# A change to a kernel

A Trainium2 kernel in Tile for eight cores. Each change is traced through the code before it is run; then its result is given, and at the end why.

## The inputs

From the reference program:

~~~python
kernel_name = 'mk_conv_preact_d2_conv_nhwc512_r4_dd1042'
_drawn_inputs = setup_float32
def setup_float32(seed: int=0):
    np.random.seed(seed)
    _w = jnp.asarray
    def _rec_inputs():
        import jax
        import jax.numpy as jnp
        _gk = jax.random.key(0)
        x = -0.0002091 + 1 * jax.random.normal(jax.random.fold_in(_gk, 1), (16, 28, 28, 128), jnp.float32)
        return x
    x = _rec_inputs()
    def _L0_conv_setup():
        import jax, jax.numpy as jnp
        import numpy as np
        from jax import lax
        NUM_GROUPS = 32
        key = jax.random.key(0)
        kx, kw = jax.random.split(key)
        B, H, Wd, Cin = (16, 28, 28, 128)
        filters = 128
        x = jax.random.normal(kx, (B, H, Wd, Cin), dtype=jnp.float32)
        W = jax.random.normal(kw, (3, 3, Cin // NUM_GROUPS, filters), dtype=jnp.float32) * 0.05
        return {'x': x, 'W': W}
    _L0_conv_all = _L0_conv_setup()
    _L0_conv_in = {k: v for k, v in _L0_conv_all.items() if k in ('W',)}
    del _L0_conv_all
    def _L1_conv_setup():
        import jax, jax.numpy as jnp
        import numpy as np
        DIM = 128
        HEADS = 16
        HEAD_DIM = DIM // HEADS
        K = 7
        R = (K - 1) // 2
        SCALE = HEAD_DIM ** (-0.5)
        key = jax.random.key(0)
        k0, k1, k2, k3 = jax.random.split(key, 4)
        x = jax.random.normal(k0, (8, 56, 56, DIM), jnp.float32)
        w_qkv = jax.random.normal(k1, (DIM, 3 * DIM), jnp.float32) * 0.02
        b_qkv = jnp.zeros((3 * DIM,), jnp.float32)
        rpb = jax.random.normal(k2, (HEADS, 2 * K - 1, 2 * K - 1), jnp.float32) * 0.02
        w_proj = jax.random.normal(k3, (DIM, DIM), jnp.float32) * 0.02
        b_proj = jnp.zeros((DIM,), jnp.float32)
        return {'x': x, 'w_qkv': w_qkv, 'b_qkv': b_qkv, 'rpb': rpb, 'w_proj': w_proj, 'b_proj': b_proj}
    _L1_conv_all = _L1_conv_setup()
    _L1_conv_in = {k: v for k, v in _L1_conv_all.items() if k in ('w_qkv', 'b_qkv', 'rpb', 'w_proj', 'b_proj')}
    del _L1_conv_all
    return {'x': x, 'L0_conv_W': _L0_conv_in['W'], 'L1_conv_w_qkv': _L1_conv_in['w_qkv'], 'L1_conv_b_qkv': _L1_conv_in['b_qkv'], 'L1_conv_rpb': _L1_conv_in['rpb'], 'L1_conv_w_proj': _L1_conv_in['w_proj'], 'L1_conv_b_proj': _L1_conv_in['b_proj']}
def setup_float32(seed=0):
    import zlib
    import numpy as np
    out = dict(_drawn_inputs(seed))
    spreads = {'L1_conv_b_qkv': (0.0, 0.416), 'L1_conv_b_proj': (0.0, 0.1)}
    factors = {'L1_conv_w_qkv': 8.0, 'L1_conv_rpb': 8.0, 'L1_conv_w_proj': 2.697}
    for name, (base, spread) in spreads.items():
        noise = np.random.default_rng([zlib.crc32(name.encode()), seed]).standard_normal(out[name].shape)
        drawn = base * np.exp(spread * noise) if base else spread * noise
        out[name] = jnp.asarray(drawn.astype(out[name].dtype))
    for name, factor in factors.items():
        out[name] = (out[name] * factor).astype(out[name].dtype)
    return out
def setup_inputs():
    return {k: jnp.asarray(v).astype(jnp.bfloat16) for k, v in setup_float32(0).items()}
~~~

## The kernel

This version passes the check below.

~~~python
import numpy as np
import ml_dtypes
import concourse.bass as bass
import concourse.tile as tile
from concourse import mybir
from concourse.libnrt import (
    TRN2_NUM_CORES_PER_NODE,
    PhysicalAddress,
    get_dma_mask_from_physical,
    logical_to_physical_core_id,
)
BF = mybir.dt.bfloat16
F32 = mybir.dt.float32
ACT = mybir.ActivationFunctionType
OP = mybir.AluOpType
SCALE = 8.0 ** -0.5
IOFF = 44
IW = 200
NK = 121
BANDS = [(0, 8, 0, 0), (8, 4, 5, 1), (12, 4, 9, 1), (16, 4, 13, 1), (20, 8, 17, 2)]
NQ = [8, 4, 8]
SLOTS = [
    [(0, 0)],
    [(0, 1), (0, 2)],
    [(0, 4)],
    [(0, 3), (1, 0)],
    [(1, 1), (1, 2), (1, 3), (2, 1)],
    [(1, 4), (2, 0)],
    [(2, 4), (3, 0)],
    [(2, 2), (2, 3), (3, 1), (3, 2)],
    [(3, 4), (4, 1)],
    [(4, 0)],
    [(4, 2), (4, 3)],
    [(4, 4)],
    [(3, 3)],
]
BLOCKS = [(0, 8), (8, 13)]
PIECES = [(0, 448), (448, 336)]
def input_shard_spec():
    return {"x": (("core_a", "core_b", "hbm"), None, None, None)}
def _start(t, q):
    return max(0, q - 3) if t == 0 else (q if t == 1 else min(q, 4))
def _shift(t, q):
    return 6 - q if t == 0 else 3 - q
def _consts():
    c = np.zeros((128, 0), np.float32)
    where = {}
    def put(name, a):
        nonlocal c
        full = np.zeros((128, a.shape[1]), np.float32)
        full[: a.shape[0]] = a
        where[name] = (c.shape[1], a.shape[1])
        c = np.concatenate([c, full], axis=1)
    p = np.arange(128)
    put("ident", np.eye(128))
    put("blk", (p[:, None] // 4 == p[None, :] // 4).astype(np.float32))
    put("rep", (np.arange(4)[:, None] == p[None, :] % 4).astype(np.float32))
    ts = np.zeros((117, 11, 99))
    for sh in range(-4, 7):
        for m in range(99):
            b = m % 11 + sh
            if 0 <= b < 13:
                ts[m // 11 * 13 + b, sh + 4, m] = 1
    put("ts", ts.reshape(117, 1089))
    cm = np.zeros((99, 20))
    kc = np.arange(99) % 11
    off = 0
    for t in range(3):
        for q in range(NQ[t]):
            s = _start(t, q)
            cm[:, off] = (kc >= s) & (kc < s + 7)
            off += 1
    put("cm", cm)
    for lo in range(7):
        base = 0 if lo < 3 else (2 if lo < 5 else 4)
        m = np.zeros((99, IW))
        for r in range(99):
            dh = r // 11 + base
            if lo <= dh <= lo + 6:
                m[r, r + IOFF] = 1
        put(f"i{lo}", m)
    put("qm", ((p[:, None] // 8) % 8 == np.arange(8)[None, :]).astype(np.float32))
    for q in (64, 32, 16):
        put(f"mk{q}", (np.arange(16)[None, :] % (128 // q) == p[:, None] // q).astype(np.float32))
        put(f"is{q}", (p[:, None] % q == np.arange(q)[None, :]).astype(np.float32))
    return c.astype(ml_dtypes.bfloat16), where
def kernel(tc, ins, outs):
    nc = tc.nc
    x, W = ins["x"], ins["L0_conv_W"]
    wqkv, bqkv = ins["L1_conv_w_qkv"], ins["L1_conv_b_qkv"]
    rpb, wproj, bproj = ins["L1_conv_rpb"], ins["L1_conv_w_proj"], ins["L1_conv_b_proj"]
    out = outs[0]
    carr, where = _consts()
    cdram = nc.inline_tensor(carr, name="ctab")
    gdram = nc.inline_tensor(
        (np.equal.outer(np.arange(128) // 4, np.arange(128) // 4) * 0.25).astype(np.float32), name="gtab"
    )
    with (
        tc.tile_pool(name="const", bufs=1) as cp,
        tc.tile_pool(name="work", bufs=2) as wp,
        tc.tile_pool(name="pp", bufs=6) as pp,
        tc.tile_pool(name="psS", bufs=2, space=bass.MemoryType.PSUM) as psS,
        tc.tile_pool(name="psO", bufs=2, space=bass.MemoryType.PSUM) as psO,
        tc.tile_pool(name="psW", bufs=2, space=bass.MemoryType.PSUM) as psW,
    ):
        land = cp.tile([112, 8, 14 * 128], BF, name="land")
        res = cp.tile([112, 14 * 128], BF, name="res")
        nconst = carr.shape[1]
        ct = cp.tile([128, nconst], BF, name="ct")
        def C(name, rows=128):
            o, n = where[name]
            return ct[0:rows, o : o + n]
        e1, e2, e3 = where["ts"][0], where["i0"][0], where["qm"][0]
        xt = []
        for i in range(2):
            xt.append(cp.tile([112, 7, 128], BF, name=f"xt{i}"))
        rp = cp.tile([16, 169], BF, name="rp")
        gm = cp.tile([128, 128], F32, name="gm")
        w4 = cp.tile([4, 9, 128], BF, name="w4")
        wq = cp.tile([128, 384], BF, name="wq")
        wpj = cp.tile([128, 128], BF, name="wpj")
        bq = cp.tile([128, 3], BF, name="bq")
        bp = cp.tile([128, 1], BF, name="bp")
        def ldx(i):
            nc.sync.dma_start(
                out=xt[i][:], in_=x[i].rearrange("h w c -> (h w) c").rearrange("(p k) c -> p k c", k=7)
            )
        nc.scalar.dma_start(out=ct[:, 0:e1], in_=cdram[:, 0:e1])
        ldx(0)
        nc.scalar.dma_start(out=w4[:], in_=W.rearrange("a b i o -> i (a b) o"))
        nc.sync.dma_start(out=gm[:], in_=gdram[:, :])
        nc.gpsimd.dma_start(out=rp[:], in_=rpb.rearrange("n a b -> n (a b)"))
        ldx(1)
        nc.scalar.dma_start(out=ct[:, e1:e2], in_=cdram[:, e1:e2])
        nc.sync.dma_start(out=wq[:], in_=wqkv[:, :])
        nc.sync.dma_start(out=ct[:, e2:e3], in_=cdram[:, e2:e3])
        nc.sync.dma_start(out=bq[:], in_=bqkv.rearrange("(a p) -> p a", p=128))
        nc.sync.dma_start(out=ct[:, e3:], in_=cdram[:, e3:])
        nc.sync.dma_start(out=wpj[:], in_=wproj[:, :])
        nc.sync.dma_start(out=bp[:], in_=bproj.rearrange("(p a) -> p a", a=1))
        xnp, vm = [], []
        for i in range(2):
            xnp.append(cp.tile([128, 30, 30], BF, name=f"xnp{i}"))
            vm.append([cp.tile([128, 5, 8, 17], BF, name=f"vm{i}{r}") for r in range(5)])
        mhalf = cp.tile([128, 1], F32, name="mhalf")
        warm = cp.tile([128, 512], BF, name="warm")
        nc.vector.memset(warm[:], 0)
        nc.gpsimd.memset(mhalf[:], -0.5)
        def zero_xnp(i):
            nc.gpsimd.memset(xnp[i][:].rearrange("p a b -> p (a b)").bitcast(mybir.dt.uint32), 0)
        def fill_pads(i):
            for r in range(5):
                nc.gpsimd.memset(vm[i][r][:, :, :, 16:17], 1.0)
            nc.gpsimd.memset(kT[i][:, :, 308:316], 0)
            nc.gpsimd.memset(xs[i][:, :, 308:316], 0)
        def heat(n):
            pz = psS.tile([128, 2, 512], F32, name="pz", tag="S")
            for u in range(n):
                nc.tensor.matmul(pz[:, u % 2, :], warm[:, 0:128], warm[:], start=True, stop=True)
        wd = cp.tile([128, 9, 128], BF, name="wd")
        pwt = []
        def wd_spread():
            pw = psS.tile([128, 2, 512], F32, name="pw", tag="S")
            pwt.extend([pw[:, 0, 0:384], pw[:, 1, 0:384]])
            pw = psO.tile([128, 384], F32, name="pw2", tag="O")
            pwt.append(pw[:])
            for a in range(3):
                nc.tensor.matmul(pwt[a], C("rep", 4), w4[:, 3 * a : 3 * a + 3, :], start=True, stop=True)
        def wd_mask(a):
            src, eng = pwt[a].rearrange("p (t c) -> p t c", c=128), nc.vector
            if a == 2:
                ws = wp.tile([128, 3, 128], BF, name="ws")
                nc.scalar.copy(ws[:], src)
                src, eng = ws[:], nc.gpsimd
            eng.tensor_tensor(
                wd[:, 3 * a : 3 * a + 3, :], src, C("blk").unsqueeze(1).broadcast_to([128, 3, 128]), OP.mult
            )
        bqs = cp.tile([128, 3], F32, name="bqs")
        def make_bq():
            nc.vector.tensor_scalar(bqs[:, 0:1], bq[:, 0:1], SCALE, None, OP.mult)
            nc.vector.tensor_copy(bqs[:, 1:3], bq[:, 1:3])
        tT = []
        coff = [0, 8 * 16, 12 * 16]
        qoff = [0, 8, 12]
        rT = cp.tile([128, 48], BF, name="rT")
        te = cp.tile([128, 11, 3, 16], BF, name="te")
        def make_rT():
            pt = psO.tile([128, 3, 16], BF, name="rtp", tag="O")
            for k, b in enumerate((0, 2, 4)):
                nc.tensor.transpose(pt[0:117, k, :], rp[:, 13 * b : 13 * b + 117], C("ident", 16)[:, 0:16])
            nc.scalar.copy(rT[0:117, :], pt[0:117].rearrange("p k n -> p (k n)"))
        def shift_T():
            pt = psS.tile([128, 2, 512], F32, name="ttp", tag="S")
            for u in range(11):
                s = 99 * (10 - u)
                nc.tensor.matmul(
                    pt[0:99, u // 6, 48 * (u % 6) : 48 * (u % 6) + 48],
                    C("ts", 117)[:, s : s + 99],
                    rT[0:117, :],
                    start=True,
                    stop=True,
                )
            for h, n in ((0, 6), (1, 5)):
                nc.scalar.activation(
                    te[0:99, 6 * h : 6 * h + n].rearrange("p u k n -> p (u k n)"), pt[0:99, h, 0 : 48 * n], ACT.Exp
                )
        def mask_T():
            tt = cp.tile([128, 3, 320], BF, name="tT")
            for t in range(3):
                nq = NQ[t]
                u0 = 0 if t == 0 else 3
                for k in range(3):
                    nc.vector.tensor_tensor(
                        tt[0:99, k, coff[t] : coff[t] + 16 * nq].rearrange("p (n q) -> p n q", q=nq),
                        te[0:99, u0 : u0 + nq, k, :].rearrange("p u n -> p n u"),
                        C("cm", 99)[:, qoff[t] : qoff[t] + nq].unsqueeze(1).broadcast_to([99, 16, nq]),
                        OP.mult,
                    )
            tT.extend(tt[:, k] for k in range(3))
        ET = {}
        def build_E(rt, t):
            nr, nq = NQ[rt], NQ[t]
            q = nr * nq
            w = 64 * nq
            ps = psS.tile([128, 2, 512], F32, name="es", tag="S")
            for r in range(nr):
                dsh = _shift(rt, r)
                lo = _start(rt, r) + dsh
                k = 0 if lo < 3 else (1 if lo < 5 else 2)
                s = IOFF + 11 * (dsh - 2 * k)
                l = C(f"i{lo}", 99)[:, s : s + 128]
                o = ps[:, r // 4, 0:w].rearrange("p (h q) -> p h q", q=4 * nq)[
                    :, :, r % 4 * nq : r % 4 * nq + nq
                ]
                nc.tensor.matmul(o, l, tT[k][0:99, coff[t] : coff[t] + 16 * nq], start=True, stop=True)
            e = cp.tile([128, 16, q], BF, name=f"E{rt}{t}")
            nc.scalar.copy(
                e[0:NK].rearrange("p h (a q) -> p a h q", q=4 * nq),
                ps[0:NK, 0 : nr // 4, 0:w].rearrange("p a (h q) -> p a h q", q=4 * nq),
            )
            ET[rt, t] = e
        gst = {}
        def stats(key, parts):
            st = wp.tile([128, 2, 6], F32, name="st")
            for h in range(2):
                nc.vector.bn_stats(st[:, h, :], parts[h])
            gst[key] = st
        def moments(key):
            st = gst[key]
            mv = wp.tile([128, 2], F32, name="mv")
            nc.vector.bn_aggr(mv[:], st[:].rearrange("p a b -> p (a b)"))
            nc.vector.scalar_tensor_tensor(mv[:, 1:2], mv[:, 0:1], mv[:, 0:1], mv[:, 1:2], OP.mult, OP.add)
            gst[key] = mv
        def group(key, pool=psW, tag="w"):
            pg = pool.tile([128, 2], F32, name="pg", tag=tag)
            nc.tensor.matmul(pg[:], gm[:], gst[key][:], start=True, stop=True)
            gst[key] = pg
        def invstd(key):
            pg = gst[key]
            gs = wp.tile([128, 2], F32, name="gs")
            nc.vector.tensor_copy(gs[:], pg[:])
            sq = wp.tile([128, 1], F32, name="sq")
            nc.vector.tensor_tensor(sq[:], gs[:, 0:1], gs[:, 0:1], OP.mult)
            ve = wp.tile([128, 1], F32, name="ve")
            nc.vector.scalar_tensor_tensor(ve[:], gs[:, 1:2], 1e-5, sq[:], OP.add, OP.subtract)
            rs = wp.tile([128, 1], F32, name="rs")
            nc.gpsimd.tensor_tensor(rs[:], ve[:], mhalf[:], OP.pow)
            gst[key] = (gs, rs)
        xb = [cp.tile([128, 784], BF, name=f"xb{i}") for i in range(2)]
        xT, x1, kT, qb, at, xs, wn = [], [], [], [], [], [], []
        for i in range(2):
            xT.append(cp.tile([128, 784], BF, name=f"xT{i}"))
            x1.append(cp.tile([128, 784], BF, name=f"x1{i}"))
            kT.append(cp.tile([128, 5, 316], BF, name=f"kT{i}"))
            xs.append(cp.tile([128, 5, 316], BF, name=f"xs{i}"))
            qb.append(cp.tile([128, 8, 28, 28], BF, name=f"qb{i}"))
            at.append(cp.tile([128, 28, 28], BF, name=f"at{i}"))
            wn.append(cp.tile([128, 384], BF, name=f"wn{i}"))
        ptt = {}
        def load_T(i):
            pt = psW.tile([128, 7, 112], BF, name="xtp", tag="w")
            for k in range(7):
                nc.tensor.transpose(pt[:, k, :], xt[i][:, k, :], C("ident", 112)[:, 0:112])
            ptt[i] = pt
        def stats1(i):
            flat = ptt[i][:].rearrange("c k p -> c (k p)")
            stats((0, i), [flat[:, 0:392], flat[:, 392:784]])
            nc.scalar.copy(xT[i][:].rearrange("c (p k) -> c k p", k=7), ptt[i][:])
        def norm1(i):
            gs, rs = gst[0, i]
            nc.vector.tensor_scalar(
                xnp[i][:, 1:29, 1:29],
                xT[i][:].rearrange("c (h w) -> c h w", w=28),
                gs[:, 0:1],
                rs[:],
                OP.subtract,
                OP.mult,
            )
        pct = {}
        def conv(i, h, hook=None):
            pool, tag = (psW, "w") if i == 0 else (psO, "O")
            pc = pool.tile([128, 14, 28], F32, name="pc", tag=tag)
            pct[i, h] = pc
            for t in range(9):
                if t == 5 and hook:
                    hook()
                kh, kw = divmod(t, 3)
                nc.tensor.matmul(
                    pc[:],
                    wd[:, t, :],
                    xnp[i][:, 14 * h + kh : 14 * h + kh + 14, kw : kw + 28],
                    start=(t == 0),
                    stop=(t == 8),
                )
        def resid1(i, h):
            sl = slice(392 * h, 392 * h + 392)
            nc.vector.tensor_tensor(x1[i][:, sl], pct[i, h][:].rearrange("c a b -> c (a b)"), xT[i][:, sl], OP.add)
            if h == 0:
                gst[1, i] = wp.tile([128, 2, 6], F32, name="st")
            nc.vector.bn_stats(gst[1, i][:, h, :], x1[i][:, sl])
        def strips(i, eng, cols=range(5)):
            v = x1[i][:].rearrange("c (h w) -> c h w", w=28)
            for c in cols:
                eng.tensor_copy(xs[i][:, c, 0:308].rearrange("c (a b) -> c a b", b=11), v[:, :, BANDS[c][2] : BANDS[c][2] + 11])
        bqf = [cp.tile([128, 1], F32, name=f"bqf{i}") for i in range(2)]
        mh = [cp.tile([128, 2], BF, name=f"mh{i}") for i in range(2)]
        def wscale(i):
            gs, rs = gst[1, i]
            nc.vector.tensor_scalar(wn[i][:], wq[:], rs[:], None, OP.mult)
            nc.vector.tensor_copy(mh[i][:, 0:1], gs[:, 0:1])
            nc.vector.tensor_tensor(mh[i][:, 1:2], gs[:, 0:1], mh[i][:, 0:1], OP.subtract)
        def qbias(i):
            pb = psW.tile([128, 2], F32, name="pb", tag="w")
            for a, c in ((0, 0), (1, 256)):
                for u in range(2):
                    nc.tensor.matmul(
                        pb[:, a : a + 1], wn[i][:, c : c + 128], mh[i][:, u : u + 1], start=(u == 0), stop=(u == 1)
                    )
            nc.vector.scalar_tensor_tensor(bqf[i][:], pb[:, 0:1], -SCALE, bqs[:, 0:1], OP.mult, OP.add)
            bv = wp.tile([128, 1], BF, name="bv")
            nc.vector.tensor_tensor(bv[:], bqs[:, 2:3], pb[:, 1:2], OP.subtract)
            gst["bv", i] = bv
        def make_bcol(i):
            pb = psW.tile([128, 1], F32, name="pbr", tag="w")
            nc.tensor.matmul(pb[:], wpj[:], gst["bv", i][:], start=True, stop=True)
            bc = wp.tile([128, 1], F32, name="bc")
            nc.vector.tensor_tensor(bc[:], pb[:], bp[:], OP.add)
            nc.scalar.activation(xb[i][:], x1[i][:], ACT.Identity, bias=bc[:])
        def kproj(i, cols=range(5), dve=False):
            for c in cols:
                pk = psW.tile([128, 308], F32, name="pk", tag="w")
                nc.tensor.matmul(
                    pk[:], wn[i][:, 128:256], xs[i][:, c, 0:308], start=True, stop=True
                )
                (nc.vector.tensor_copy if dve else nc.scalar.copy)(kT[i][:, c, 0:308], pk[:])
        qTt = {}
        def qproj(i, h):
            if h == 0:
                qTt[i] = wp.tile([128, 784], BF, name="qT")
            pq = psW.tile([128, 392], F32, name="pq", tag="w")
            sl = slice(392 * h, 392 * h + 392)
            nc.tensor.matmul(pq[:], wn[i][:, 0:128], x1[i][:, sl], start=True, stop=True)
            nc.scalar.activation(qTt[i][:, sl], pq[:], ACT.Identity, bias=bqf[i][:], scale=SCALE)
        def qexpand(i, r0, r1, ns=range(8)):
            sl = slice(28 * r0, 28 * r1)
            for n in ns:
                nc.vector.tensor_scalar(
                    qb[i][:, n].rearrange("c a b -> c (a b)")[:, sl],
                    qTt[i][:, sl],
                    C("qm")[:, n : n + 1],
                    None,
                    OP.mult,
                )
        def vproj(i, r, dve=False):
            kr = BANDS[r][2]
            for cs in ((0, 1, 2), (3, 4)):
                n = len(cs)
                pv = psW.tile([128, 4, 128], F32, name="pv", tag="w")
                for u, c in enumerate(cs):
                    nc.tensor.matmul(
                        pv[:, u, :],
                        xs[i][:, c, 11 * kr : 11 * kr + 128],
                        wn[i][:, 256:384],
                        start=True,
                        stop=True,
                    )
                dst = vm[i][r][0:NK, cs[0] : cs[0] + n, :, 0:16]
                src = pv[0:NK, 0:n, :].rearrange("p t (a d) -> p t a d", d=16)
                (nc.vector.tensor_copy if dve else nc.scalar.copy)(dst, src)
        live = {}
        def tiles_of(si):
            off, res_ = 0, []
            for r, c in SLOTS[si]:
                q = BANDS[r][1] * BANDS[c][1]
                res_.append((r, c, off, q))
                off += q
            return res_, off
        def scores(i, si):
            S = psS.tile([128, 2, 512], F32, name="S", tag="S")
            P = pp.tile([128, 1024], BF, name="P")
            info, width = tiles_of(si)
            n = len(info)
            for r, c, off, q in info:
                q0, nr, kr, _ = BANDS[r]
                c0, ncl, _, _ = BANDS[c]
                for hh in range(2):
                    pr = slice(64 * hh, 64 * hh + 64)
                    nc.tensor.matmul(
                        S[:, hh, 8 * off : 8 * off + 8 * q].rearrange("p (h a b) -> p h a b", h=8, b=ncl),
                        kT[i][pr, c, 11 * kr : 11 * kr + 128],
                        qb[i][pr, :, q0 : q0 + nr, c0 : c0 + ncl],
                        start=True,
                        stop=True,
                        tile_position=(64 * hh, 0),
                    )
            nc.scalar.activation(
                P[0:NK, 0 : 16 * width].rearrange("p (t a x) -> p t a x", t=n, a=2),
                S[0:NK, :, 0 : 8 * width].rearrange("p a (t x) -> p t a x", t=n),
                ACT.Exp,
            )
            live[i, si] = P
        def weigh(i, si):
            P = live[i, si]
            runs = []
            for r, c, off, q in tiles_of(si)[0]:
                ty = (BANDS[r][3], BANDS[c][3])
                if runs and runs[-1][0] == ty:
                    runs[-1][3] += 1
                else:
                    runs.append([ty, off, q, 1])
            for ty, off, q, n in runs:
                for eng, h0, h1 in ((nc.gpsimd, 0, 6), (nc.vector, 6, 16)):
                    pv_ = P[0:NK, 16 * off : 16 * off + 16 * n * q].rearrange("p (t x) -> p t x", t=n)[
                        :, :, h0 * q : h1 * q
                    ]
                    ev = ET[ty][0:NK, h0:h1].rearrange("p h q -> p (h q)").unsqueeze(1)
                    eng.tensor_tensor(pv_, pv_, ev.broadcast_to([NK, n, (h1 - h0) * q]), OP.mult)
        def mix(i, si):
            P = live.pop((i, si))
            info, width = tiles_of(si)
            units = []
            step = 2 if len(info) > 2 else len(info)
            for a in range(0, len(info), step):
                us = info[a : a + step]
                A = psO.tile([128, 3, 8, 17], F32, name="A", tag="O")
                q = us[0][3]
                nh = 128 // q
                for u, (r, c, off, _) in enumerate(us):
                    for z in range(16 // nh):
                        ps_ = slice(z * nh // 2, (z + 1) * nh // 2)
                        nc.tensor.matmul(
                            A[:, u, ps_, :],
                            P[0:NK, 16 * off + 128 * z : 16 * off + 128 * z + 128],
                            vm[i][r][0:NK, c, ps_, :],
                            start=True,
                            stop=True,
                        )
                n = len(us)
                R = wp.tile([128, 2, 8], F32, name="R", bufs=4)
                nc.vector.reciprocal(R[:, 0:n, :], A[:, 0:n, :, 16])
                Rm = wp.tile([128, 2, 8, 2], F32, name="Rm", bufs=4)
                nc.vector.tensor_tensor(
                    Rm[:, 0:n].rearrange("p u a b -> p (u a) b"),
                    R[:, 0:n].rearrange("p u a -> p (u a)").unsqueeze(2).broadcast_to([128, 8 * n, 2]),
                    C(f"mk{q}").rearrange("p (a b) -> p a b", b=2).unsqueeze(1).broadcast_to([128, n, 8, 2])
                    if n > 1
                    else C(f"mk{q}").rearrange("p (a b) -> p a b", b=2),
                    OP.mult,
                )
                An = wp.tile([128, 2, 8, 2, 8], BF, name="An", bufs=4)
                nc.vector.tensor_tensor(
                    An[:, 0:n].rearrange("p u a b d -> p (u a) b d"),
                    A[:, 0:n, :, 0:16].rearrange("p u a (b d) -> p (u a) b d", d=8),
                    Rm[:, 0:n].rearrange("p u a b -> p (u a) b").unsqueeze(3).broadcast_to([128, 8 * n, 2, 8]),
                    OP.mult,
                )
                units.append((us, An))
            live["u", i, si] = units
        def turn(i, si):
            T = psW.tile([128, 64], F32, name="T", tag="w")
            info = tiles_of(si)[0]
            for us, An in live.pop(("u", i, si)):
                for u, (r, c, off, q) in enumerate(us):
                    nc.tensor.matmul(
                        T[:, off : off + q],
                        An[:, u].rearrange("p a b d -> p (a b d)"),
                        C(f"is{q}"),
                        start=True,
                        stop=True,
                    )
            runs = []
            for r, c, off, q in info:
                if runs and runs[-1][0] == r and runs[-1][1] + runs[-1][4] == c:
                    runs[-1][4] += 1
                else:
                    runs.append([r, c, off, q, 1])
            for r, c, off, q, n in runs:
                q0, nr, _, _ = BANDS[r]
                c0, ncl, _, _ = BANDS[c]
                nc.scalar.copy(
                    at[i][:, q0 : q0 + nr, c0 : c0 + n * ncl].rearrange("p a (t b) -> p t a b", t=n),
                    T[:, off : off + n * q].rearrange("p (t a b) -> p t a b", t=n, b=ncl),
                )
        def project(i, b):
            t0, n = PIECES[b]
            k = n // 112
            po = psW.tile([112, 4, 128], F32, name="po", tag="w")
            a2 = at[i][:].rearrange("c a b -> c (a b)")[:, t0 : t0 + n].rearrange("c (p k) -> c p k", k=k)
            x2 = xb[i][:, t0 : t0 + n].rearrange("c (p k) -> c p k", k=k)
            for u in range(k):
                nc.tensor.matmul(po[:, u, :], x2[:, :, u], C("ident"), start=True, stop=False)
                nc.tensor.matmul(po[:, u, :], a2[:, :, u], wpj[:], start=False, stop=True)
            c0 = 128 * (7 * i + 4 * b)
            nc.scalar.copy(res[:, c0 : c0 + 128 * k], po[:, 0:k, :].rearrange("p k c -> p (k c)"))
        def start():
            zero_xnp(0)
            heat(5)
            zero_xnp(1)
            fill_pads(0)
            fill_pads(1)
            load_T(0)
            stats1(0)
            wd_spread()
            moments((0, 0))
            make_rT()
            heat(1)
            group((0, 0))
            wd_mask(0)
            invstd((0, 0))
            wd_mask(2)
            wd_mask(1)
            load_T(1)
            shift_T()
            norm1(0)
            stats1(1)
            moments((0, 1))
            mask_T()
            conv(0, 0, lambda: group((0, 1), psO, "O"))
            invstd((0, 1))
            conv(0, 1)
            norm1(1)
            resid1(0, 0)
            resid1(0, 1)
            moments((1, 0))
            build_E(0, 0)
            build_E(0, 1)
            strips(0, nc.gpsimd, range(0, 3))
            conv(1, 0)
            build_E(0, 2)
            build_E(1, 0)
            conv(1, 1, lambda: group((1, 0)))
            invstd((1, 0))
            make_bq()
            resid1(1, 0)
            strips(0, nc.gpsimd, range(3, 5))
            wscale(0)
            build_E(1, 1)
            build_E(1, 2)
            build_E(2, 1)
            qbias(0)
            qproj(0, 0)
            kproj(0, (0,))
            qexpand(0, 0, 8)
            kproj(0, (1,))
            build_E(2, 0)
            qproj(0, 1)
            make_bcol(0)
            resid1(1, 1)
            moments((1, 1))
        todo = [
            lambda: [kproj(0, (2,)), kproj(0, (3,)), vproj(0, 0)],
            lambda: [kproj(0, (4,)), qexpand(0, 8, 18, range(0, 4))],
            lambda: [vproj(0, 1), qexpand(0, 8, 18, range(4, 8)), build_E(2, 2)],
            lambda: [vproj(0, 2), group((1, 1)), invstd((1, 1)), strips(1, nc.gpsimd, range(0, 2))],
            lambda: [qexpand(0, 18, 28, range(0, 4)), strips(1, nc.gpsimd, range(2, 4))],
            lambda: [qexpand(0, 18, 28, range(4, 8)), strips(1, nc.gpsimd, range(4, 5))],
            lambda: [vproj(0, 3), wscale(1)],
            lambda: [qbias(1), qproj(1, 0)],
            lambda: [vproj(0, 4), kproj(1, (0,), True)],
            lambda: [qproj(1, 1), kproj(1, (1,), True)],
            lambda: [kproj(1, (2,), True), qexpand(1, 0, 8, range(0, 4))],
            lambda: [qexpand(1, 0, 8, range(4, 8)), kproj(1, (3,))],
            lambda: [vproj(1, 0), kproj(1, (4,))],
            lambda: [qexpand(1, 8, 18, range(0, 4)), vproj(1, 1)],
            lambda: [qexpand(1, 8, 18, range(4, 8)), make_bcol(1)],
            lambda: [vproj(1, 2, True)],
            lambda: [qexpand(1, 18, 28, range(0, 4))],
            lambda: [qexpand(1, 18, 28, range(4, 8))],
            lambda: [vproj(1, 3, True)],
            lambda: [vproj(1, 4, True)],
        ]
        def attend(cc):
            def ship(pieces):
                for arm in tc.SwitchCoreId([mybir.EngineType.Pool, mybir.EngineType.SP], n=TRN2_NUM_CORES_PER_NODE):
                    rank = arm.logical % 8
                    for i, b in pieces:
                        t0, n = PIECES[b]
                        k = n // 112
                        cs = slice(128 * (7 * i + 4 * b), 128 * (7 * i + 4 * b + k))
                        sem = cc.sems[2 * i + b]
                        ov = out.rearrange("(r i) h w c -> i r (h w) c", i=2)[i][:, t0 : t0 + n, :].rearrange(
                            "r (p k) c -> p r (k c)", k=k
                        )
                        if rank:
                            dst_phys = logical_to_physical_core_id(
                                arm.logical - rank, arm.node_id_4, trn_type="TRN2"
                            )
                            pa = PhysicalAddress.from_phys(dst_phys)
                            mask = get_dma_mask_from_physical(arm.pa.phys, dst_phys)
                            cc.remote_dma(
                                land[:, rank, cs],
                                res[:, cs],
                                remote_sem=sem,
                                pid=pa.pnc,
                                routing_id=pa.rid,
                                dma_engine_mask=mask,
                            )
                        else:
                            inc = 0
                            for r in range(1, 8):
                                sp = logical_to_physical_core_id(arm.logical + r, arm.node_id_4, trn_type="TRN2")
                                inc += bin(get_dma_mask_from_physical(sp, arm.pa.phys)).count("1")
                            nc.sync.dma_start(out=ov[:, 0:1], in_=res[:, cs].unsqueeze(1))
                            if (i, b) == (0, 0):
                                cc.wait_entry_barrier(synchronizes=[land[:]])
                            cc.wait_inc(sem, inc, acquire=[land[:, :, cs]])
                            nc.sync.dma_start(out=ov[:, 1:8], in_=land[:, 1:8, cs])
            seq = [(i, si) for i in range(2) for si in range(13)]
            LAG = 3
            n = len(seq)
            for k in range(n + LAG + 1):
                if k < n:
                    scores(*seq[k])
                if LAG <= k < n + LAG:
                    mix(*seq[k - LAG])
                if k > LAG:
                    turn(*seq[k - LAG - 1])
                if k < n:
                    weigh(*seq[k])
                if k > LAG:
                    i, si = seq[k - LAG - 1]
                    for b in range(2):
                        if si == BLOCKS[b][1] - 1:
                            project(i, b)
                if todo:
                    todo.pop(0)()
                if k == 18:
                    ship([(0, 0), (0, 1)])
            ship([(1, 0), (1, 1)])
        with tc.collective(replica_groups=[list(range(8))], shared_outs=[land[:]], sems=4) as cc:
            with tc.manual_schedule(
                engines={
                    mybir.EngineType.PE,
                    mybir.EngineType.Activation,
                    mybir.EngineType.DVE,
                    mybir.EngineType.Pool,
                }
            ):
                start()
                attend(cc)
~~~

## The check

Each version is built for the chip and then run in the instruction-level simulator with its race detector on. The run must end, and the outputs must be finite and agree with the reference within bounds. A version can fail by a data race, a semaphore race, a deadlock, NaN or inf, wrong values, a read of memory that it has not written, or a refusal by the build. The simulator fills memory that was never written with NaN and refuses most reads of bytes that still belong to an earlier tile. Tile gives a tile its slot at its first write; tiles of one tag take their slots in the order in which the code first writes them, while other ready work may be reordered; a deadlock over slots is found when the kernel is built.

## Change 1, to the kernel above

~~~diff
--- before.py
+++ after.py
@@ -35,6 +35,7 @@
     [(3, 3)],
 ]
 BLOCKS = [(0, 8), (8, 13)]
+QROWS = [(0, 8), (8, 12), (20, 8)]
 PIECES = [(0, 448), (448, 336)]
 def input_shard_spec():
     return {"x": (("core_a", "core_b", "hbm"), None, None, None)}
@@ -273,7 +274,7 @@
             x1.append(cp.tile([128, 784], BF, name=f"x1{i}"))
             kT.append(cp.tile([128, 5, 316], BF, name=f"kT{i}"))
             xs.append(cp.tile([128, 5, 316], BF, name=f"xs{i}"))
-            qb.append(cp.tile([128, 8, 28, 28], BF, name=f"qb{i}"))
+            qb.append([cp.tile([128, 8, n, 28], BF, name=f"qb{i}{n0}") for n0, n in QROWS])
             at.append(cp.tile([128, 28, 28], BF, name=f"at{i}"))
             wn.append(cp.tile([128, 384], BF, name=f"wn{i}"))
         ptt = {}
@@ -354,22 +355,16 @@
                 )
                 (nc.vector.tensor_copy if dve else nc.scalar.copy)(kT[i][:, c, 0:308], pk[:])
         qTt = {}
-        def qproj(i, h):
-            if h == 0:
-                qTt[i] = wp.tile([128, 784], BF, name="qT")
-            pq = psW.tile([128, 392], F32, name="pq", tag="w")
-            sl = slice(392 * h, 392 * h + 392)
-            nc.tensor.matmul(pq[:], wn[i][:, 0:128], x1[i][:, sl], start=True, stop=True)
-            nc.scalar.activation(qTt[i][:, sl], pq[:], ACT.Identity, bias=bqf[i][:], scale=SCALE)
-        def qexpand(i, r0, r1, ns=range(8)):
-            sl = slice(28 * r0, 28 * r1)
+        def qproj(i, b):
+            r0, n = QROWS[b]
+            qTt[i, b] = wp.tile([128, n * 28], BF, name=f"qT{b}")
+            pq = psW.tile([128, n * 28], F32, name="pq", tag="w")
+            nc.tensor.matmul(pq[:], wn[i][:, 0:128], x1[i][:, 28 * r0 : 28 * (r0 + n)], start=True, stop=True)
+            nc.scalar.activation(qTt[i, b][:], pq[:], ACT.Identity, bias=bqf[i][:], scale=SCALE)
+        def qexpand(i, b, ns=range(8)):
             for n in ns:
                 nc.vector.tensor_scalar(
-                    qb[i][:, n].rearrange("c a b -> c (a b)")[:, sl],
-                    qTt[i][:, sl],
-                    C("qm")[:, n : n + 1],
-                    None,
-                    OP.mult,
+                    qb[i][b][:, n].rearrange("c a b -> c (a b)"), qTt[i, b][:], C("qm")[:, n : n + 1], None, OP.mult
                 )
         def vproj(i, r, dve=False):
             kr = BANDS[r][2]
@@ -402,13 +397,15 @@
             n = len(info)
             for r, c, off, q in info:
                 q0, nr, kr, _ = BANDS[r]
+                b = 0 if r == 0 else (2 if r == 4 else 1)
+                q0 -= QROWS[b][0]
                 c0, ncl, _, _ = BANDS[c]
                 for hh in range(2):
                     pr = slice(64 * hh, 64 * hh + 64)
                     nc.tensor.matmul(
                         S[:, hh, 8 * off : 8 * off + 8 * q].rearrange("p (h a b) -> p h a b", h=8, b=ncl),
                         kT[i][pr, c, 11 * kr : 11 * kr + 128],
-                        qb[i][pr, :, q0 : q0 + nr, c0 : c0 + ncl],
+                        qb[i][b][pr, :, q0 : q0 + nr, c0 : c0 + ncl],
                         start=True,
                         stop=True,
                         tile_position=(64 * hh, 0),
@@ -419,7 +416,7 @@
                 ACT.Exp,
             )
             live[i, si] = P
-        def weigh(i, si):
+        def weigh(i, si, engs=(0, 1)):
             P = live[i, si]
             runs = []
             for r, c, off, q in tiles_of(si)[0]:
@@ -429,16 +426,17 @@
                 else:
                     runs.append([ty, off, q, 1])
             for ty, off, q, n in runs:
-                for eng, h0, h1 in ((nc.gpsimd, 0, 6), (nc.vector, 6, 16)):
+                for eng, h0, h1 in [((nc.gpsimd, 0, 7), (nc.vector, 7, 16))[e] for e in engs]:
                     pv_ = P[0:NK, 16 * off : 16 * off + 16 * n * q].rearrange("p (t x) -> p t x", t=n)[
                         :, :, h0 * q : h1 * q
                     ]
                     ev = ET[ty][0:NK, h0:h1].rearrange("p h q -> p (h q)").unsqueeze(1)
                     eng.tensor_tensor(pv_, pv_, ev.broadcast_to([NK, n, (h1 - h0) * q]), OP.mult)
-        def mix(i, si):
+        def mix(i, si, filler=None):
             P = live.pop((i, si))
             info, width = tiles_of(si)
             units = []
+            todo_n = []
             step = 2 if len(info) > 2 else len(info)
             for a in range(0, len(info), step):
                 us = info[a : a + step]
@@ -458,6 +456,11 @@
                 n = len(us)
                 R = wp.tile([128, 2, 8], F32, name="R", bufs=4)
                 nc.vector.reciprocal(R[:, 0:n, :], A[:, 0:n, :, 16])
+                todo_n.append((us, A, q, n, R))
+            if filler:
+                filler()
+            todo_m = []
+            for us, A, q, n, R in todo_n:
                 Rm = wp.tile([128, 2, 8, 2], F32, name="Rm", bufs=4)
                 nc.vector.tensor_tensor(
                     Rm[:, 0:n].rearrange("p u a b -> p (u a) b"),
@@ -467,6 +470,8 @@
                     else C(f"mk{q}").rearrange("p (a b) -> p a b", b=2),
                     OP.mult,
                 )
+                todo_m.append((us, A, n, Rm))
+            for us, A, n, Rm in todo_m:
                 An = wp.tile([128, 2, 8, 2, 8], BF, name="An", bufs=4)
                 nc.vector.tensor_tensor(
                     An[:, 0:n].rearrange("p u a b d -> p (u a) b d"),
@@ -560,32 +565,29 @@
             qbias(0)
             qproj(0, 0)
             kproj(0, (0,))
-            qexpand(0, 0, 8)
-            kproj(0, (1,))
+            qexpand(0, 0)
             build_E(2, 0)
-            qproj(0, 1)
-            make_bcol(0)
             resid1(1, 1)
             moments((1, 1))
         todo = [
-            lambda: [kproj(0, (2,)), kproj(0, (3,)), vproj(0, 0)],
-            lambda: [kproj(0, (4,)), qexpand(0, 8, 18, range(0, 4))],
-            lambda: [vproj(0, 1), qexpand(0, 8, 18, range(4, 8)), build_E(2, 2)],
+            lambda: [kproj(0, (1,)), kproj(0, (2,)), vproj(0, 0), qproj(0, 1)],
+            lambda: [kproj(0, (3,)), qexpand(0, 1, range(0, 4))],
+            lambda: [kproj(0, (4,)), vproj(0, 1), qexpand(0, 1, range(4, 8)), build_E(2, 2)],
             lambda: [vproj(0, 2), group((1, 1)), invstd((1, 1)), strips(1, nc.gpsimd, range(0, 2))],
-            lambda: [qexpand(0, 18, 28, range(0, 4)), strips(1, nc.gpsimd, range(2, 4))],
-            lambda: [qexpand(0, 18, 28, range(4, 8)), strips(1, nc.gpsimd, range(4, 5))],
-            lambda: [vproj(0, 3), wscale(1)],
-            lambda: [qbias(1), qproj(1, 0)],
-            lambda: [vproj(0, 4), kproj(1, (0,), True)],
-            lambda: [qproj(1, 1), kproj(1, (1,), True)],
-            lambda: [kproj(1, (2,), True), qexpand(1, 0, 8, range(0, 4))],
-            lambda: [qexpand(1, 0, 8, range(4, 8)), kproj(1, (3,))],
+            lambda: [qproj(0, 2), make_bcol(0), strips(1, nc.gpsimd, range(2, 4))],
+            lambda: [qexpand(0, 2, range(0, 4)), strips(1, nc.gpsimd, range(4, 5)), wscale(1)],
+            lambda: [vproj(0, 3), qbias(1), qexpand(0, 2, range(4, 8))],
+            lambda: [qproj(1, 0), vproj(0, 4)],
+            lambda: [kproj(1, (0,)), qexpand(1, 0, range(0, 4))],
+            lambda: [kproj(1, (1,), True), qexpand(1, 0, range(4, 8))],
+            lambda: [kproj(1, (2,)), qproj(1, 1)],
+            lambda: [kproj(1, (3,), True), qexpand(1, 1, range(0, 4))],
             lambda: [vproj(1, 0), kproj(1, (4,))],
-            lambda: [qexpand(1, 8, 18, range(0, 4)), vproj(1, 1)],
-            lambda: [qexpand(1, 8, 18, range(4, 8)), make_bcol(1)],
+            lambda: [qexpand(1, 1, range(4, 8)), vproj(1, 1)],
+            lambda: [make_bcol(1), qproj(1, 2)],
             lambda: [vproj(1, 2, True)],
-            lambda: [qexpand(1, 18, 28, range(0, 4))],
-            lambda: [qexpand(1, 18, 28, range(4, 8))],
+            lambda: [qexpand(1, 2, range(0, 4))],
+            lambda: [qexpand(1, 2, range(4, 8))],
             lambda: [vproj(1, 3, True)],
             lambda: [vproj(1, 4, True)],
         ]
@@ -629,14 +631,18 @@
             LAG = 3
             n = len(seq)
             for k in range(n + LAG + 1):
-                if k < n:
-                    scores(*seq[k])
-                if LAG <= k < n + LAG:
-                    mix(*seq[k - LAG])
                 if k > LAG:
                     turn(*seq[k - LAG - 1])
                 if k < n:
-                    weigh(*seq[k])
+                    scores(*seq[k])
+                    weigh(*seq[k], (0,))
+                def fill():
+                    if 1 <= k <= n:
+                        weigh(*seq[k - 1], (1,))
+                if LAG <= k < n + LAG:
+                    mix(*seq[k - LAG], fill)
+                else:
+                    fill()
                 if k > LAG:
                     i, si = seq[k - LAG - 1]
                     for b in range(2):
~~~

### Trace

1. The hunks.
- `QROWS` is new: query row blocks (0,8), (8,12), (20,8).
- `qb[i]` becomes three `cp` tiles `[128, 8, n, 28]`, the same bytes in total.
- `qproj(i, b)` allocates `qT{b}` in `wp` (bufs 2) and `pq` `[128, n*28]` under tag "w". `qexpand(i, b, ns)` writes `qb[i][b][:, n]` whole.
- `scores` maps band `r` to block `b` and rebases `q0`.
- `weigh` takes `engs`; the head split moves from 6 to 7.
- `mix` is cut into three loops (A and R, then Rm, then An), with `filler` after the first. It touches tags "O", R, Rm and An.
- `start` loses `kproj(0,(1,))`, `qproj(0,1)` and `make_bcol(0)`; `todo` is reordered.
- The main loop becomes turn, scores, Pool weigh, mix with the DVE weigh of k-1, project, todo.

2. Indices in `scores`. r=0: b=0, q0=0, nr=8, inside 8 rows. r=1, 2, 3: b=1, q0=0, 4, 8, nr=4, so the last ends at 12, the size of block 1. r=4: b=2, q0=20-20=0, nr=8. `qproj` reads `x1` columns 0:224, 224:560 and 560:784, which cover all 784. The largest `pq` is 336 fp32 = 1344 bytes, under one 2 KiB bank. `tensor_scalar` writes n*28 elements from an n*28 source, bf16 in SBUF on DVE.

3. Space. Old `qT`: 1568 bytes × 2 = 3136. New: (448+672+448) × 2 = 3136. PSUM tags keep their bank sizes. Each `qT{b}` is allocated twice, once per image, into two slots, so none waits.

4. Is each `kT` and `qb` of image 0 written before `scores` reads it? `todo[k]` is traced at the end of trip k, after `scores(seq[k])`.
- k=0, (0,0): `kproj(0,(0,))` and `qexpand(0,0)` in `start`.
- k=1, (0,1),(0,2): kT 1 and 2 from todo0.
- k=2, (0,4): needs `kT[0][:, 4]`. todo1 is `[kproj(0, (3,)), qexpand(0, 1, range(0, 4))]`. `kproj(0, (4,))` stands in todo2, which is popped at the end of trip 2.

In the passing version todo1 held `kproj(0, (4,))`, one trip ahead of this read. The change moved it back by one entry.

5. Following that suspicion. `SLOTS[2]` is `[(0, 4)]`, and `for r, c in SLOTS[si]` gives r=0, c=4. With `seq[2] = (0, 2)`, trip 2 runs `scores(0, 2)`. BANDS[0] gives kr=0, so the stationary operand is `kT[i][pr, c, 11 * kr : 11 * kr + 128]` = `kT[0][pr, 4, 0:128]`.

Who has written those bytes by then? The writers of `kT[0]` are:
- `fill_pads`: `nc.gpsimd.memset(kT[i][:, :, 308:316], 0)`, columns 308:316 only;
- `kproj`: `kT[i][:, c, 0:308]`, so far c=0 (`start`), c=1 and 2 (todo0), c=3 (todo1).

No line writes `kT[0][:, 4, 0:128]` before this point. The pop `todo.pop(0)()` comes after `scores` in the loop body, and the diff does not move it. Dependencies follow trace order, so the later `kproj(0,(4,))` copy counts as a write after this read and waits for the matmul. On PE the `pk` matmul for c=4 is also written after the two score matmuls, and the Trainium skill page "TensorE: Matmul & The Clock Gate" states that matmuls start and end in program order. The read therefore meets unwritten memory on every schedule and on all eight cores.

6. How it shows. The two accesses are ordered, so it is no race. `kT[0]` is a `cp` tile with bufs 1, already given its slot by the pad memset; the bytes hold the NaN fill. The check lists a read of unwritten memory as a failure of its own, and the matmul at trip 2 is that read. If the simulator lets the read through, S becomes NaN, `Exp` carries it into P, `mix(0,2)` at k=5 into A and An, `turn` at k=6 into `at[0]` rows 0:8, columns 20:28, and `project(0,0)` into the output.

7. Remaining reads of image 0.
- k=3, (0,3),(1,0): kT3 from todo1; `qb[0][1]` heads 0-3 from todo1, 4-7 from todo2, from `qproj(0,1)` in todo0.
- Block 2 is first read at k=8, (4,1): `qproj(0,2)` todo4, expands todo5 and todo6.
- `mix(0,si)` runs at k=si+3. vm0 todo0; vm1 todo2, needed k=6; vm2 todo3, needed k=7; vm3 todo6, needed k=9; vm4 todo7, needed k=11.
- `ET[2,2]` comes from todo2 and is first used for (4,4) at k=11. (0,4) at k=2 uses `ET[0,2]` from `start`.
- `xb[0]` todo4, read by `project(0,0)` at k=11.
All of these are written in time.

8. Image 1, `scores` at k=13+si. `wscale(1)` todo5 follows `invstd((1,1))` todo3; `qbias(1)` todo6; `qproj(1,0)` todo7; expands todo8 and 9. kT 0..4 come from todo8..12, the last needed at k=15. Block 1: `qproj` todo10, expands todo11 and todo13, needed k=16. Block 2: todo14, 16, 17, needed k=21. vm: todo12 (k=16), 13 (k=19), 15 (k=20), 18 (k=22), 19 (k=24). `make_bcol(1)` todo14 precedes `project(1,0)` at k=24. The slip of step 4 does not recur here.

9. Is P fully weighed before `mix`? Pool covers heads 0:7 of `seq[k]` at trip k, DVE heads 7:16 at trip k+1, and `mix` reads at k+3. For the last, `seq[25]`: `fill` at k=26 meets `1 <= k <= n` with n=26, and `live[1,12]` is popped only at k=28. The two column ranges are disjoint. At most four or five P tiles are live against `bufs=6`.

10. Does the split `mix` deadlock on tag "O"? Four-tile slots (4 and 7) have step 2, hence two A tiles held together until the An loop. `psO` has two slots. No slot has more than four tiles, so no third A is asked for. The next trip's A waits on An instructions that precede it on DVE and need only earlier PE work. `fill` between them waits on `Exp` of trip k-1, which precedes on ACT. R, Rm and An have four slots at two per trip, and `turn` for `seq[k-4]` reads the An of trip k-1 before trip k's `mix`. No cycle forms.

11. `bv` (bufs 2): image 0's tile now lives to todo4, image 1's is allocated in todo6, two allocations in two slots. Tag "w" tiles are each evacuated by the instruction written right after their matmuls.

12. Weighing. The build should go through, since shapes, space and slots close in steps 2, 3 and 10. One fault stands, certain on every schedule: `scores(0,2)` reads `kT[0][:, 4, 0:128]` one `todo` entry before `kproj(0,(4,))` writes it. The forecast is failure at that read of never-written memory; the runner-up is that it is reported as the NaN that follows from it.

Verdict before the run: it reads memory that it has not written, or goes out of bounds (chance of passing: 2 in 100).

### Result

The version read memory that it had not written, or went out of bounds.

~~~text
concourse.bass_interp.WorkerFailure: Worker process crashed during simulation: 1 (exit code 1), 2 (exit code 1), 3 (exit code 1), 4 (exit code 1), 5 (exit code 1), 6 (exit code 1), 7 (exit code 1), 8 (exit code 1)
Worker 1 raised RuntimeError: Attempt to read data for sbuf tensor kT0_161 (id: 40) accessed memory that's uninitialized
(The other workers' errors are in this exception's `raised`, and on stderr.)
~~~

## Trying a fix

Steps 4 and 5 found this: `kT0` in the message is `kT[0]`, read by `scores(0, 2)` at column 4. The repair must supply `kproj(0, (4,))` by the end of trip 1; steps 7 and 8 leave no second slip.

~~~diff
--- before.py
+++ after.py
@@ -572,6 +572,6 @@
         todo = [
             lambda: [kproj(0, (1,)), kproj(0, (2,)), vproj(0, 0), qproj(0, 1)],
-            lambda: [kproj(0, (3,)), qexpand(0, 1, range(0, 4))],
-            lambda: [kproj(0, (4,)), vproj(0, 1), qexpand(0, 1, range(4, 8)), build_E(2, 2)],
+            lambda: [kproj(0, (3,)), kproj(0, (4,)), qexpand(0, 1, range(0, 4))],
+            lambda: [vproj(0, 1), qexpand(0, 1, range(4, 8)), build_E(2, 2)],
             lambda: [vproj(0, 2), group((1, 1)), invstd((1, 1)), strips(1, nc.gpsimd, range(0, 2))],
             lambda: [qproj(0, 2), make_bcol(0), strips(1, nc.gpsimd, range(2, 4))],
~~~

Trip 1 now writes `kT[0][:, 4, 0:308]` before trip 2 traces its score matmuls; `xs[0]` strip 4 and `wn[0]` come from `start`. No tile is added. Two `pk` tiles run back to back in two "w" slots, each emptied by its own ACT copy, so no cycle forms. The remaining risk is a fault the crash hid, in the split `mix` or image 1, but its reads and slots close on paper. Chance of passing: 93 in 100.

The patched version passed the check.

The run confirms that the patched version ends clean with outputs in bounds; it was not run on a chip. The patch cures the fault: key strip 4 is written before its first read. It gives up only the change's delay of that one call, so the second entry holds two `kproj` calls. Adding the call to the first entry would also precede the read. No run tested the split `mix` alone.

## Why change 1 failed

The deciding rule comes from the code: `todo.pop(0)()` stands after `scores` in the loop body, so entry k serves only trip k+1 and later. Before the change, `kproj(0, (4,))` stood in the second entry, which protected the read at trip 2.

A chip would be harmed too (not run): the matmuls would take stale SBUF bytes as the keys of the queries at rows 0:8, columns 20:28 of each core's first image.

The trace in hindsight. The forecast was right. Steps 4 and 5 decided it.

Step 11 is false in "each evacuated by the instruction written right after their matmuls". The `pc` of `conv(0, 0)`, tag "w", is read by `resid1(0, 0)` only after `invstd((0, 1))`, `conv(0, 1)` and `norm1(1)`. Those lines are unchanged and had no bearing on the result.

The result settles the doubt of step 6: the simulator stopped at the read, before any NaN spread. The patched version keeps the split `mix` and `weigh`, which bears out the conclusions of steps 9 and 10 in the build and the simulator only. The trace named no second fault, and the run showed none.

To carry over. When deferred producers in a list such as `todo` are reordered, tabulate for each slice the trip of its first read from the actual slot order, which here visits column 4 before column 3. An entry popped at the end of trip k serves only trip k+1 and later.
